# A change to a kernel

A Trainium2 kernel in raw Bass. Each change is traced through the code before it is run; then its result is given, and at the end why.

## The inputs

From the reference program:

~~~python
kernel_name = 'mk_seq_preln_d1_jaxref_r2_58f5d5'
~~~

The reference program's inputs, by name, type and shape:

~~~text
L0_attn_hidden_states: float32 [4, 1024, 1024]
L0_attn_Wq: float32 [1024, 1024]
L0_attn_bq: float32 [1024]
L0_attn_Wk: float32 [1024, 1024]
L0_attn_bk: float32 [1024]
L0_attn_Wv: float32 [1024, 1024]
L0_attn_bv: float32 [1024]
L0_ffn_weight: float32 [1024, 1024]
L0_ffn_scale_weight: float32 [1024]
L0_ffn_bias: float32 [1024]
~~~

## The kernel

This version passes the check below. Parts that the changes do not touch are left out, as marked.

~~~python
from contextlib import ExitStack
import concourse.bass as bass
from concourse import mybir
# ... lines 4 to 9 stand in the diff
P = 128
BATCH, SEQ, HID, HEADS = 4, 1024, 1024, 16
HD = HID // HEADS
PAIRS = HEADS // 2
KC = HID // P
TILES = SEQ // P
HALF = 512
QUARTER = 256
BLK = 128
STEPS = SEQ // (2 * BLK)
TOPK = 64
EPS = 1e-5
# ... lines 22 to 28 stand in the diff
GUESS_LINKS = 5
LN_LINKS = GUESS_LINKS + 3 * NEWTON
SKIP = float(1 << 20)
ROWS = BATCH * SEQ * HEADS
TOKENS = BATCH * SEQ
# ... lines 34 to 38 left out
HALF_HEADS = HEADS // 2
HALF_PAIRS = PAIRS // 2
def build(nc, rows_in, cols_in, wstream, bq, bk, bv, scale_ffn, bias_ffn, out):
    q_rows = nc.dram_tensor("q_rows", (SEQ * HEADS, HD), F32, kind="Internal").ap()
    ctx_rows = nc.dram_tensor("ctx_rows", (ROWS, HD), F32, kind="Internal").ap()
    stat_rows = nc.dram_tensor("stat_rows", (BATCH, 2, SEQ), F32, kind="Internal").ap()
    idx_dram = nc.dram_tensor("idx_dram", (BATCH, 2 * HEADS * TOPK), U32, kind="Internal").ap()
# ... lines 46 to 48 left out
    with ExitStack() as ctx:
        FIRST = TILES // 2
        def sb(name, shape, dt=F32):
            return ctx.enter_context(nc.sbuf_tensor(name, shape, dt))
        def sem(name):
            return ctx.enter_context(nc.semaphore(name))
        xT_hi, xT_lo = sb("xT_hi", [P, KC, SEQ], F32R), sb("xT_lo", [P, KC, SEQ], F32R)
        q_store = sb("q_store", [P, PAIRS, SEQ])
# ... lines 57 to 59 left out
        qT_cur = sb("qT_cur", [P, SEQ])
        q_nat = sb("q_nat", [P, TILES, P])
# ... lines 62 to 68 stand in the diff
        x_buf, x_norm = sb("x_buf", [P, 2, HID]), sb("x_norm", [P, 2, HID])
        ident = sb("ident", [P, P])
        bq_c, bk_c, bv_c = sb("bq_c", [P, PAIRS]), sb("bk_c", [P, PAIRS]), sb("bv_c", [P, PAIRS])
        bias_b = sb("bias_b", [P, HID])
        ln_stats, ln_mv = sb("ln_stats", [P, TILES, 2, 6]), sb("ln_mv", [P, TILES, 2])
        ln_var, ln_bits = sb("ln_var", [P, TILES]), sb("ln_bits", [P, TILES], U32)
        ln_rstd, ln_sq, ln_less = (sb(name, [P, TILES]) for name in ("ln_rstd", "ln_sq", "ln_less"))
        ln_minus_half = sb("ln_minus_half", [P, TILES])
        first_sum, first_neg, first_sq = (sb(name, [P, TILES - FIRST]) for name in ("first_sum", "first_neg", "first_sq"))
        zero_c = sb("zero_c", [P, 1])
        norms = sb("norms", [P, TILES, HEADS])
# ... lines 80 to 89 left out
        q_sel = sb("q_sel", [P, PAIRS, HD])
# ... lines 91 to 94 left out
        ctx_out = sb("ctx_out", [P, 2, 2, 2, HD])
        g_ctx = sb("g_ctx", [P, PAIRS, HD])
# ... lines 97 to 100 left out
        ahead_c = [q_nat[:, :, :].rearrange("p t d -> p (t d)"), qT_cur[:, :]]
        ahead_hb = [w_raw[b][:, :] for b in range(AHEAD)]
        proj = ctx.enter_context(nc.psum_tensor("proj", [P, 2, 512], F32))
        score = ctx.enter_context(nc.psum_tensor("score", [P, 1024], F32))
        turn = ctx.enter_context(nc.psum_tensor("turn", [P, 1024], F32))
        pv = ctx.enter_context(nc.psum_tensor("pv", [P, 512], F32))
        misc = ctx.enter_context(nc.psum_tensor("misc", [P, 512], F32))
        score4 = score[:, :].rearrange("p (g k) -> p g k", g=4)
        const_in = sem("const_in"); bias_in = sem("bias_in"); ident_zero = sem("ident_zero"); ident_set = sem("ident_set")
        base_set = sem("base_set"); pad_zero = sem("pad_zero"); edge_zero = sem("edge_zero")
# ... lines 111 to 123 left out
        proj_free = [sem(f"proj_free{h}") for h in range(2)]
# ... lines 125 to 131 left out
        sel_in = [sem(f"sel_in{half}") for half in range(2)]
        qh_set = sem("qh_set"); q_split = sem("q_split")
# ... lines 134 to 139 stand in the diff
        pv_free = sem("pv_free")
        inv_set = sem("inv_set")
# ... lines 142 to 152 left out
        def window(i):
            lo, hi = max(0, i * BLK - BLK // 2), min(SEQ, (i + 1) * BLK + BLK // 2)
            return lo, hi, lo - (i * BLK - BLK // 2)
        def groups(s):
            if s == 0:
                return [(0, 64, 256), (1, 0, 256)]
            if s == STEPS - 1:
                return [(0, 0, 256), (1, 0, 192)]
# ... lines 161 to 168 stand in the diff
        SCALE_AT = {(4, 1): (0,), (4, 2): (1,), (4, 3): (2,), (4, 6): (3,), (5, 1): (4,), (5, 2): (5,), (5, 3): (6,), (6, 1): (7,)}
        LO_AT = {(6, 3): (0, 1), (6, 4): (2, 3, 4), (6, 5): (5,), (6, 6): (6, 7), (7, 1): (0, 1, 2, 3), (7, 2): (4, 5, 6, 7)}
# ... lines 171 to 173 left out
        X_COUNT = 2 * TILES
        score_banks = [score[:, h * 512:h * 512 + 512] for h in range(2)]
        proj_banks, turn_banks = [proj[:, h, :] for h in range(2)], [turn[:, h * 512:h * 512 + 512] for h in range(2)]
        passed = sem("passed")
        def apart(eng):
            eng.sem_inc(passed, 1)
        block = ctx.enter_context(nc.Block())
        @block.sync
        def _(sp):
            for b in range(2):
                sp.sem_inc(q_stored[b], 16)
                sp.sem_inc(o_stored[b], 16)
            sp.sem_inc(col_in, 16)
            for t in range(TILES):
# ... lines 188 to 190 left out
                if t == 1:
                    for dst, src in ((bq_c, bq), (bk_c, bk), (bv_c, bv)):
                        sp.dma_start(dst[:, :], src).then_inc(const_in, 16)
            def load_slice(n, i):
                b, count = i % 2, n * BUFS + i // 2
                sp.wait_ge(w_split[b], count + 1)
                sp.dma_start(w_raw[b][:, :], wstream[i % SLICES]).then_inc(raw_in[b], 16)
            def store_ctx(n, hp, s):
# ... lines 199 to 204 stand in the diff
                        sp.wait_ge(rows_seen, n * TILES + 2 * j + b - 1)
                    apart(sp)
                    sp.dma_start(x_buf[:, b, :], rows_in[n * TILES + 2 * j + b + TILES]).then_inc(rows_loaded[b], 16)
            def load_column(n, k):
                sp.wait_ge(q_split, n * PAIRS + k + 1)
                apart(sp)
                sp.wait_ge(col_in, n * (16 * (KC - 1)) + 16 * k + 16)
                apart(sp)
                sp.dma_start(q_store[:, k, :],
                             cols_in[n * KC + k + KC]).then_inc(col_in, 16)
            def load_last_column(n, following):
                if following:
                    sp.wait_ge(rows_seen, n * TILES + TILES)
                    apart(sp)
                sp.dma_start(x_buf[:, 1, :], cols_in[n * KC + 2 * KC - 1]).then_inc(last_col_in, 16)
            def save_stats(n):
                sp.wait_ge(stat_set, n + 1)
                apart(sp)
# ... lines 223 to 225 left out
            def spread_stats(n):
                sp.wait_ge(stat_out, n * 32 + 32)
                apart(sp)
                sp.wait_ge(top_step, (n + 1) * (2 * TOP_LINKS))
                apart(sp)
# ... lines 231 to 252 left out
            def stores(n, hp, next_slices, following):
# ... lines 254 to 256 left out
                if hp == HALF_PAIRS:
                    if following:
                        spread_stats(n)
                    else:
# ... lines 261 to 266 stand in the diff
                if next_slices:
                    sp.wait_ge(w_split[1], n * BUFS + PAIRS // 2 + 3 + hp)
                    sp.dma_start(w_raw[1][:, :], next_slices[1]).then_inc(raw_in[1], 16)
                store_ctx(n, hp, 2)
# ... lines 271 to 276 stand in the diff
                if following:
                    load_rows(n, 0)
# ... lines 279 to 283 left out
                        sp.dma_start(q_tiles[:, 4 * h:4 * h + 4, i * P:i * P + P],
                                     q_nat[:, 4 * h:4 * h + 4, :]).then_inc(q_stored[h], 16)
# ... lines 286 to 291 stand in the diff
                    if hp < PAIRS - 2:
                        stores(n, hp, [wstream[PAIRS + 4 + 2 * hp], wstream[PAIRS + 5 + 2 * hp]], following)
# ... lines 294 to 308 left out
            def load_pair(j):
                for b in range(2):
                    sp.wait_ge(h_set, 2 * j + b + 1)
                    apart(sp)
                    load_x(2 * j + 2 + b, b)
            EARLY = (BATCH - 1) * TILES - AHEAD
# ... lines 315 to 326 left out
        def _(pool):
            for b in range(2):
                pool.sem_inc(w_split[b], 1)
                pool.sem_inc(ctx_stored[b], 16)
            pool.memset(ident[:, :], 0.0).then_inc(ident_zero, 1)
            pool.wait_ge(ident_zero, 1)
            pool.affine_select(out=ident[:, :], in_=ident[:, :], compare_op=ALU.not_equal, fill=1.0, base=0,
# ... lines 334 to 337 left out
            def split(n, i, b, count, bank=None, done=None):
                pool.wait_ge(raw_in[b], 16 * count + 16)
# ... lines 340 to 343 left out
                pool.wait_ge(w_hi_set, n * SLICES + i + 1)
# ... lines 345 to 356 left out
            def store_rows(n, half):
                pool.wait_ge(idx_set, n * 4 + 2 * half + 2)
                apart(pool)
                rows = idx_dram[n].rearrange("(g h s) -> h g s", g=2, s=TOPK)
                pool.dma_start(rows[half * HALF_HEADS:(half + 1) * HALF_HEADS], idx_out[:, :, :]).then_inc(idx_dma, 16)
            def load_columns(n, half):
                pool.wait_ge(idx_dma, n * 32 + 16 * half + 16)
                apart(pool)
                rows = idx_dram[n].rearrange("(g e r s) -> r s g e", g=2, r=2, s=TOPK)
# ... lines 366 to 448 left out
        def _(pe):
            pe.wait_ge(ident_set, 1)
            pe.wait_ge(edge_zero, 1)
            def project(b, half, bank, part):
                terms = [(w, x, k) for w, x in ((w_hi, xT_hi), (w_lo, xT_hi), (w_hi, xT_lo)) for k in range(KC)]
                for m in range(12 * part, 12 * part + 12):
                    w, x, k = terms[m]
                    mm = pe.matmul(proj[:, bank, :], w[b][:, k * P:k * P + P], x[:, k, half * HALF:half * HALF + HALF],
                                   start=(m == 0), stop=(m == 23), skip_group_check=True)
                return mm
            def project_half(n, i, half, parts=(0, 1)):
                b = i % 2
                for part in parts:
                    if part == 0:
                        if half == 0:
                            pe.wait_ge(w_split[b], n * BUFS + i // 2 + 2)
                        pe.wait_ge(proj_free[half], n * SLICES + i + 1)
                    mm = project(b, half, half, part)
                    if part == 1:
                        mm.then_inc(proj_done[half], 1)
            def project_pair(first, count, b, half, part):
                if part == 0:
                    if half == 0:
                        pe.wait_ge(w_split[b], count + 2)
                    pe.wait_ge(proj_free[b], first + half + 1)
                mm = project(b, half, b, part)
                if part == 1:
                    mm.then_inc(proj_done[b], 1)
            def turn_first(t):
                src, bank = q_store[:, t, :], (score_banks, turn_banks)[t % 2]
                pe.wait_ge(xn_set, t + 1)
                for h in range(2):
                    if t >= 2:
                        pe.wait_ge(xT_set, 2 * (t - 2) + h + 1)
                    for k in range(KC // 2):
                        c = h * HALF + k * P
                        mm = pe.transpose(bank[h][:, k * P:k * P + P], src[:, c:c + P], ident[:, :])
                    mm.then_inc(x_turned, 1)
# ... lines 487 to 492 left out
            def turn_norms(n, half):
# ... lines 494 to 496 left out
                for t in range(TILES):
                    mm = pe.transpose(score[0:HALF_HEADS, t * P:t * P + P], norms[:, t, heads], ident[:, :])
                mm.then_inc(norm_turned, 1)
            def turn_early_q(n, hp, h):
                pe.wait_ge(proj_free[hp], n * SLICES + h + 2)
# ... lines 502 to 505 left out
                apart(pe)
                for t in range(4):
                    c = h * HALF + t * P
                    last = pe.transpose(turn[:, h * 512 + t * P:h * 512 + t * P + P], q_store[:, hp, c:c + P],
                                        ident[:, :])
                last.then_inc(q_turned[h], 1)
            def project_q(n, j, norms_too=False):
# ... lines 513 to 522 left out
                else:
                    for part in range(2):
                        project_pair(n * SLICES + PAIRS, n * BUFS + PAIRS // 2, 0, 0, part)
                turn_q(n, 2 * j + 1, 1)
            def scores(u, s, first):
                if s == 0:
                    pe.wait_ge(q_split, u + 1)
                if s < 2:
                    pe.wait_ge(proj_free[1], first + s + 2)
                for qs, ks, first, stop in ((qT_hi, kT_hi, True, False), (qT_lo, kT_hi, False, False),
                                            (qT_hi, kT_lo, False, True)):
                    for b in range(2):
                        i = 2 * s + b
                        lo, hi, col = window(i)
                        for h in range(2):
                            r = slice(h * HD, h * HD + HD)
                            at = h * 512 + b * 256 + col
                            mm = pe.matmul(score[:, at:at + hi - lo], qs[r, i * BLK:i * BLK + BLK], ks[r, lo:hi],
                                           start=(first and b == 0), stop=stop, skip_group_check=True)
                mm.then_inc(scored, 1)
            def turn_p(u, s):
                for h in range(2):
                    pe.wait_ge(exp_set, 2 * (u * EVENTS + s) + h + 1)
                    if s == 0:
                        apart(pe)
                    for b in range(2):
                        for c in range(2):
                            a, z = tile_tokens(2 * s + b + c)
                            rows = z - a
                            col = h * 512 + b * 256 + c * P
                            src = col + (64 if (rows < P and c == 0) else 0)
                            mm = pe.transpose(turn[0:rows, col:col + P], probs[:, src:src + rows], ident[:, :])
# ... lines 555 to 560 stand in the diff
                        g = h * 2 + b
                        for c in range(2):
# ... lines 563 to 584 stand in the diff
                        mm = pe.matmul(score[:, h * 512:h * 512 + 512], qs[:, :], ks[:, h * 512:h * 512 + 512],
                                       start=first, stop=stop, skip_group_check=True)
                mm.then_inc(scored, 1)
            def turn_gp(u):
                pe.wait_ge(exp_set, 2 * (u * EVENTS + EVENTS))
                apart(pe)
                for j in range(TILES + 1):
                    a, z = tile_tokens(j)
                    dst = turn[0:z - a, (j - 1) * P:j * P] if 0 < j else misc[0:64, 0:P]
                    mm = pe.transpose(dst, probs[:, a:z], ident[:, :])
                mm.then_inc(p_turned, 2)
            def global_weigh(u):
                pe.wait_ge(pT_set, 2 * (u * EVENTS + EVENTS))
                pe.wait_ge(pv_free, u * EVENTS + EVENTS)
                for j in range(TILES + 1):
                    col = ((j - 1) % (TILES + 1)) * P
                    mm = pe.matmul(pv[:, 0:P], pT[:, col:col + P], v_nat[:, j, :, :].rearrange("p h d -> p (h d)"),
                                   start=(j == 0), stop=(j == TILES))
                mm.then_inc(pv_done, 1)
            def turn_lin(t, b):
# ... lines 605 to 607 left out
                for k in range(KC):
                    mm = pe.transpose(turn[:, k * P:k * P + P], x_norm[:, b, k * P:k * P + P], ident[:, :])
                mm.then_inc(lin_turned, 1)
            def linear(t, b, half):
# ... lines 612 to 617 left out
                for m, (x, w, k) in enumerate(terms):
                    mm = pe.matmul(proj[:, half, :], x[b][:, k * P:k * P + P], w[:, k, half * 512:half * 512 + 512],
                                   start=(m == 0), stop=(m == 23), skip_group_check=True)
                mm.then_inc(lin_done[half], 1)
            def turn_ahead(b):
# ... lines 623 to 627 left out
                for k in range(KC):
                    mm = pe.transpose(turn[:, k * P:k * P + P], ahead_c[b][:, k * P:k * P + P], ident[:, :])
                mm.then_inc(ahead_turned, 1)
            def linear_ahead(b, half, part):
                if part == 0:
                    if half == 0:
                        pe.wait_ge(ahead_split, b + 1)
                        pe.wait_ge(proj_free[b], BATCH * SLICES + 1)
                    else:
                        pe.wait_ge(ahead_out[b], half)
                mm = project(b, half, b, part)
                if part == 1:
                    mm.then_inc(ahead_done[b], 1)
            def attend(n, hp, following=True, last=False):
                u = n * PAIRS + hp
                first = n * SLICES + PAIRS + 2 * hp
                ahead = last and not following
                def part(k):
# ... lines 646 to 649 left out
                    else:
                        project_pair(first + 2, n * BUFS + PAIRS // 2 + 1 + hp, (k // 2) % 2, k // 4, k % 2)
# ... lines 652 to 662 stand in the diff
                turn_p(u, 0)
# ... lines 664 to 670 stand in the diff
                part(2)
                weigh(u, 1)
                turn_p(u, 2)
                scores(u, 3, first)
# ... lines 675 to 689 left out
            def opening_q(b, quarter, part):
                half, at = divmod(quarter, 2)
                if part == 0 and quarter == 0:
                    pe.wait_ge(w_split[b], 2)
                if part == 0 and at == 0:
                    pe.wait_ge(proj_free[b], half + 1)
# ... lines 696 to 698 left out
                for m in range(12 * part, 12 * part + 12):
# ... lines 700 to 702 left out
                    mm = pe.matmul(proj[:, b, at * QUARTER:at * QUARTER + QUARTER], w[b][:, k * P:k * P + P],
                                   x[:, k, quarter * QUARTER:quarter * QUARTER + QUARTER],
                                   start=(m == 0), stop=(m == 23), skip_group_check=True)
                if part == 1 and at == 1:
                    mm.then_inc(proj_done[b], 1)
# ... lines 708 to 711 left out
            def rest(n, following):
# ... lines 713 to 717 left out
                for part in range(2):
                    project_pair(n * SLICES + PAIRS, n * BUFS + PAIRS // 2, 1, 0, part)
                project_pair(n * SLICES + PAIRS, n * BUFS + PAIRS // 2, 0, 1, 0)
                turn_norms(n, 1)
                project_pair(n * SLICES + PAIRS, n * BUFS + PAIRS // 2, 0, 1, 1)
                for part in range(2):
                    project_pair(n * SLICES + PAIRS, n * BUFS + PAIRS // 2, 1, 1, part)
                pe.wait_ge(norm_rows_set, n * 2 + 2)
                apart(pe)
# ... lines 727 to 767 left out
        @block.scalar
        def _(act):
# ... lines 770 to 776 stand in the diff
                for h in range(2):
                    act.wait_ge(x_turned, 2 * t + h + 1)
                    act.copy(xT_hi[:, 4 * h:4 * h + 4, t * P:t * P + P],
                             bank[h].rearrange("p (k t) -> p k t", t=P)).then_inc(xT_hi_set, 1)
            def column_hi(n, i, half):
                k, tok = COLS[i], slice(half * HALF, half * HALF + HALF)
                act.wait_ge(col_scaled, n * KC + i + 1)
                if i == 0:
                    act.wait_ge(proj_done[1], n * SLICES + SLICES - 1 + half)
                apart(act)
                act.copy(xT_hi[:, k, tok], column(k)[:, tok]).then_inc(xT_hi_set, 1)
            def early_q_out(n, hp, h):
                act.wait_ge(proj_done[hp], n * SLICES + h + 1)
                apart(act)
                act.activation(q_store[:, hp, h * HALF:h * HALF + HALF], proj[:, hp, :], ACT.Identity,
                               bias=bq_c[:, hp:hp + 1]).then_inc(proj_free[hp], 1)
            def q_out(n, hp, h):
                act.wait_ge(proj_done[h], n * SLICES + hp + 1)
                apart(act)
                tok = slice(h * HALF, h * HALF + HALF)
                act.activation(qT_cur[:, tok], proj[:, h, :], ACT.Identity,
                               bias=bq_c[:, bass.ds(hp, 1)]).then_inc(qT_set[h], 1)
                act.activation(q_store[:, bass.ds(hp, 1), tok].rearrange("p a t -> p (a t)"), proj[:, h, :], ACT.Identity,
                               bias=bq_c[:, bass.ds(hp, 1)]).then_inc(proj_free[h], 1)
            def q_nat_out(n, hp, h):
# ... lines 802 to 804 left out
                act.copy(q_nat[:, 4 * h:4 * h + 4, :].rearrange("p t d -> p (t d)"),
                         turn[:, h * 512:h * 512 + 512]).then_inc(q_nat_set[h], 1)
            def norms_out(n, half):
                act.wait_ge(norm_turned, n * 2 + half + 1)
                act.wait_ge(top_step, n * (2 * TOP_LINKS) + half * TOP_LINKS)
                apart(act)
                act.copy(norm_rows[:, 0, :], score[0:HALF_HEADS, :]).then_inc(norm_rows_set, 1)
# ... lines 812 to 820 left out
                q_nat_out(n, 2 * j + 1, 0)
                q_nat_out(n, 2 * j + 1, 1)
# ... lines 823 to 843 stand in the diff
                    act.wait_ge(max_set, 2 * (u * EVENTS + s) + h + 1)
                    for b in range(2):
                        lo, hi, col = window(2 * s + b)
                        at, g = h * 512 + b * 256 + col, 4 * s + 2 * h + b
                        last = act.activation(probs[:, at:at + hi - lo], score[:, at:at + hi - lo], ACT.Exp,
                                              bias=neg_max[:, g:g + 1], accum_out=row_sum[:, g:g + 1])
                    last.then_inc(exp_set, 1)
            def global_exps(u):
                act.wait_ge(max_set, 2 * (u * EVENTS + EVENTS))
                g = 4 * STEPS
                act.activation(probs[:, :], score[:, :], ACT.Exp, bias=neg_max[:, g:g + 1],
                               accum_out=row_sum[:, g:g + 1]).then_inc(exp_set, 2)
            def p_out(u, s):
                for h in range(2):
                    act.wait_ge(p_turned, 2 * (u * EVENTS + s) + h + 1)
                    act.copy(pT[:, h * 512:h * 512 + 512], turn[:, h * 512:h * 512 + 512]).then_inc(pT_set, 1)
            def gp_out(u):
                act.wait_ge(p_turned, 2 * (u * EVENTS + EVENTS))
                act.copy(pT[:, 0:1024], turn[:, :])
                act.copy(pT[:, 1024:1152], misc[:, 0:P]).then_inc(pT_set, 2)
            def lin_hi(t, b):
                act.wait_ge(lin_turned, t + 1)
                act.copy(xlT_hi[b][:, :].rearrange("p (k t) -> p k t", k=KC), turn8).then_inc(lin_hi_set, 1)
            def ahead_hi(b):
                act.wait_ge(ahead_turned, b + 1)
                act.wait_ge(proj_done[b], BATCH * SLICES)
                act.copy(w_hi[b][:, :].rearrange("p (k t) -> p k t", k=KC), turn8).then_inc(ahead_hi_set, 1)
            def attend(n, hp, following=True, early=False, last=False):
# ... lines 872 to 880 left out
                def columns(place):
                    if early or last:
                        for i in HI_AT.get((hp, place), ()):
# ... lines 884 to 900 stand in the diff
                p_out(u, 2)
                exps(u, 3)
# ... lines 903 to 919 left out
            def batch(n, following):
# ... lines 921 to 930 left out
                k_hi_out(n, 0, 1)
                with act.Fori(0, PAIRS - 2) as hp:
# ... lines 933 to 939 stand in the diff
                if k > 1:
                    act.wait_ge(sums_set, k - 1)
                act.activation(spare[k % 2], q_store[:, t, :], ACT.Identity,
                               accum_out=first_sum[:, t - FIRST:t - FIRST + 1]).then_inc(sums_set, 1)
            def first_squares(t):
# ... lines 945 to 947 left out
                act.activation(spare[k % 2], q_store[:, t, :], ACT.Square, bias=first_neg[:, t - FIRST:t - FIRST + 1],
                               accum_out=first_sq[:, t - FIRST:t - FIRST + 1]).then_inc(squares_set, 1)
            for t in range(FIRST, TILES):
                first_sums(t)
            act.wait_ge(sums_set, TILES - FIRST)
# ... lines 953 to 962 left out
            for t in range(FIRST, TILES):
# ... lines 964 to 971 left out
            def store_out(t, b):
                act.wait_ge(o_set, 2 * t + 4)
                apart(act)
# ... lines 975 to 983 left out
        def _(dve):
            dve.sem_inc(pv_free, 1)
            dve.sem_inc(o_set, 2)
            for h in range(2):
                dve.sem_inc(q_squared[h], 1)
            dve.memset(idx_f[:, TOPK - 2:TOPK - 1], 0.0)
# ... lines 990 to 996 stand in the diff
            dve.tensor_tensor(q_sq[:, 2:3], zero_c[:, :], zero_c[:, :], ALU.mult)
            dve.wait_ge(pad_zero, 1)
# ... lines 999 to 1015 left out
            def roots(steps, size=1, at=0, between=None, stages=(0, 1), given=None):
                links = [1 if 0 in stages else GUESS_LINKS]
                link = link_of(steps, links, between)
                var, minus_half, bits, rstd, sq, less = (x[:, at:at + size] for x in (ln_var, ln_minus_half, ln_bits, ln_rstd,
                                                                                      ln_sq, ln_less))
                if 0 in stages:
                    dve.wait_ge(ln_step, steps + 1)
                    apart(dve)
                    if given is not None:
                        last = given()
                    else:
                        for i in range(at, at + size):
                            last = dve.bn_aggr(ln_mv[:, i, :], ln_stats[:, i, :, :].rearrange("p a b -> p (a b)"))
                    link(last)
                    dve.tensor_scalar(minus_half, ln_mv[:, at:at + size, 1], EPS, -0.5, ALU.add, ALU.mult)
                    link(dve.tensor_scalar(var, ln_mv[:, at:at + size, 1], EPS, None, ALU.add))
# ... lines 1032 to 1044 left out
            def row_moments(n, j):
                for b in range(2):
                    dve.wait_ge(rows_loaded[b], n * (8 * TILES) + 16 * j + 16)
                    apart(dve)
                    moments(x_buf[:, b, :], 2 * j + b, seen=rows_seen)
            def row_roots(n, stage):
                if stage == 0:
                    dve.wait_ge(rows_seen, n * TILES + TILES)
                    apart(dve)
                    dve.sem_inc(ln_step, 1)
                roots(FIRST_STEPS + n * LN_LINKS, TILES, stages=(stage,))
                if stage == 1:
                    dve.sem_inc(stat_set, 1)
# ... lines 1058 to 1071 left out
            def first_lo(t):
                bank = (score_banks, turn_banks)[t % 2]
                for h in range(2):
                    dve.wait_ge(xT_hi_set, 2 * t + h + 1)
                    at = (slice(None), slice(4 * h, 4 * h + 4), slice(t * P, t * P + P))
                    dve.tensor_tensor(xT_lo[at], bank[h].rearrange("p (k t) -> p k t", t=P), xT_hi[at].bitcast(F32),
                                      ALU.subtract).then_inc(xT_set, 1)
            def column_lo(n, i, half):
                k, tok = COLS[i], slice(half * HALF, half * HALF + HALF)
# ... lines 1081 to 1084 left out
            def norm_of(n, hp, h):
# ... lines 1086 to 1089 left out
                dve.tensor_reduce(norms[:, 4 * h:4 * h + 4, bass.ds(2 * hp, 2)],
                                  q_sq[:, :].rearrange("p (t h d) -> p t h d", h=2, d=HD),
                                  AX.X, ALU.add).then_inc(norm_set, 1)
                dve.wait_ge(norm_set, n * (2 * PAIRS) + 2 * hp + h + 1)
            def split_q(u, hp):
                src = q_store[:, bass.ds(hp, 1), :].rearrange("p a t -> p (a t)")
                dve.tensor_scalar(qT_hi[:, :], src, HD ** -0.5, None, ALU.mult).then_inc(qh_set, 1)
                dve.wait_ge(qh_set, u + 1)
                dve.scalar_tensor_tensor(qT_lo[:, :], src, HD ** -0.5, qT_hi[:, :].bitcast(F32),
                                         ALU.mult, ALU.subtract).then_inc(q_split, 1)
            def k_lo_out(n, hp, h):
                tok = slice(h * HALF, h * HALF + HALF)
                dve.wait_ge(k_hi_set[h], n * PAIRS + hp + 1)
                dve.scalar_tensor_tensor(kT_lo[:, tok], proj[:, 1, :], bk_c[:, bass.ds(hp, 1)],
                                         kT_hi[:, tok].bitcast(F32), ALU.add, ALU.subtract).then_inc(proj_free[1], 1)
# ... lines 1105 to 1107 left out
            def top_find(n, half, k):
                r, step = divmod(k, 3)
# ... lines 1110 to 1112 left out
                apart(dve)
                if step == 0:
                    ins = dve.max(top_val[:, :], now)
                elif step == 1:
# ... lines 1117 to 1120 left out
            def top_rows(n, half):
# ... lines 1122 to 1124 left out
                for e in range(2):
                    dve.tensor_scalar(idx_eq[:, e, :], idx_f[:, 0:top], float(e * (SEQ - 1)), None, ALU.is_equal)
# ... lines 1127 to 1130 left out
                apart(dve)
# ... lines 1132 to 1136 left out
                dve.tensor_copy(idx_out[:, 1, top:TOPK], idx_skip[:, top:TOPK]).then_inc(idx_set, 1)
                if half == 1:
# ... lines 1139 to 1144 stand in the diff
            def maxima(u, s):
                dve.wait_ge(scored, u * EVENTS + s + 1)
# ... lines 1147 to 1164 left out
            def pv_out(u, s):
# ... lines 1166 to 1168 left out
                dve.tensor_tensor(ctx_out[:, s % 2].rearrange("p b h d -> p h b d"),
                                  pv[:, 0:4 * HD].rearrange("p (h b d) -> p h b d", h=2, b=2),
                                  row_inv[:, 4 * s:4 * s + 4].rearrange("p (h b) -> p h b", h=2).unsqueeze(3)
                                  .broadcast_to([P, 2, 2, HD]), ALU.mult).then_inc(pv_free, 1)
            def pad_q(n, u, hp, half):
                dve.wait_ge(sel_in[half], (n + 1) * (16 * HALF_PAIRS))
                for h in range(2):
                    r = slice(h * HD, h * HD + HD)
                    last = dve.tensor_scalar(q_pad[r, r], q_sel[r, bass.ds(hp, 1), :].rearrange("p a d -> p (a d)"),
                                             HD ** -0.5, None, ALU.mult)
                last.then_inc(pad_set, 1)
            def g_out(n, u, hp):
                dve.wait_ge(pv_done, u * EVENTS + EVENTS)
                dve.wait_ge(inv_set, u * EVENTS + EVENTS)
                for h in range(2):
                    r = slice(h * HD, h * HD + HD)
                    last = dve.tensor_scalar(g_ctx[r, bass.ds(hp, 1), :].rearrange("p a d -> p (a d)"),
                                             pv[r, h * HD:h * HD + HD], row_inv[r, 4 * STEPS:4 * STEPS + 1], None, ALU.mult)
# ... lines 1187 to 1203 left out
            def out_ahead(b, half):
                cols = slice(half * HALF, half * HALF + HALF)
# ... lines 1206 to 1208 left out
                dve.tensor_tensor(ahead_c[b][:, cols], proj[:, b, :], ahead_hb[b][:, cols], ALU.add).then_inc(ahead_out[b], 1)
# ... lines 1210 to 1231 left out
            def attend(n, hp, half, top=(), following=True):
# ... lines 1233 to 1244 left out
                        ahead_norm(*AHEAD_AT[hp, place])
                ahead = last and not following
# ... lines 1247 to 1261 stand in the diff
                columns(2)
                pv_out(u, 1)
# ... lines 1264 to 1291 left out
                columns(5)
                if ahead:
# ... lines 1294 to 1299 stand in the diff
                columns(6)
                if not last:
# ... lines 1302 to 1314 left out
            def given_means():
                dve.wait_ge(neg_set, 1)
                dve.tensor_scalar(ln_mv[:, FIRST:TILES, 0], first_neg[:, :], -1.0, None, ALU.mult).then_inc(ln_step, 1)
            def given_variances():
                dve.wait_ge(squares_set, TILES - FIRST)
                return dve.tensor_scalar(ln_mv[:, FIRST:TILES, 1], first_sq[:, :], 1.0 / HID, None, ALU.mult)
# ... lines 1321 to 1328 left out
            roots(LN_LINKS, FIRST, at=FIRST, given=given_variances)
            first_normalise(FIRST)
            first_lo(3)
            for t in range(FIRST + 1, TILES):
                first_normalise(t)
            for t in range(FIRST, TILES):
                first_lo(t)
            dve.wait_ge(const_in, 48)
            def batch(n, following):
# ... lines 1338 to 1342 left out
                for j in range(PAIRS // 4, PAIRS // 2):
                    for i, (b, h) in enumerate(((0, 0), (0, 1), (1, 0), (1, 1))):
                        norm_of(n, 2 * j + b, h)
                        r = 4 * (j - PAIRS // 4) + i
# ... lines 1347 to 1357 stand in the diff
                attend(n, 2, 0, range(15, 21), following)
                attend(n, 3, 0, range(21, TOP_STEPS), following)
# ... lines 1360 to 1364 left out
            def lin_out(t, b, half, turn2):
                cols = slice(half * 512, half * 512 + 512)
# ... lines 1367 to 1370 left out
                dve.tensor_tensor(lin_o[:, b, cols], proj[:, half, :], lin_hb[:, b, cols], ALU.add).then_inc(o_set, 1)
# ... lines 1372 to 1383 left out
def kernel(**inputs):
# ... lines 1385 to 1394 left out
    arrays = {
        "rows": np.asarray(inputs["L0_attn_hidden_states"]).reshape(-1, P, HID),
        "cols": np.concatenate([np.asarray(inputs["L0_attn_hidden_states"]).transpose(0, 2, 1).reshape(-1, SEQ),
                                np.asarray(inputs["L0_ffn_weight"]).T]).reshape(-1, P, SEQ),
# ... lines 1399 to 1410 left out
~~~

## The check

Each version is built for the chip and then run in the instruction-level simulator with its race detector on. The run must end, and the outputs must be finite and agree with the reference within bounds. A version can fail by a data race, a semaphore race, a deadlock, NaN or inf, wrong values, a read of memory that it has not written, or a refusal by the build. The simulator fills memory that was never written with NaN and refuses most reads of bytes that still belong to an earlier tile.

## Change 1, to the kernel above

~~~diff
--- before.py
+++ after.py
@@ -4,6 +4,7 @@
 F32 = mybir.dt.float32
 F32R = mybir.dt.float32r
 U32 = mybir.dt.uint32
+U16 = mybir.dt.uint16
 ALU = mybir.AluOpType
 ACT = mybir.ActivationFunctionType
 AX = mybir.AxisListType
@@ -22,7 +23,6 @@
 SLICES = 3 * PAIRS
 BUFS = SLICES // 2
 EVENTS = STEPS + 1
-MISC = 4
 ROUNDS = BATCH + 1
 NEWTON = 3
 ROOT_GUESS = 0x5F3759DF
@@ -62,7 +62,8 @@
         q_sq = sb("q_sq", [P, SEQ // 2])
         qT_hi, qT_lo = sb("qT_hi", [P, SEQ], F32R), sb("qT_lo", [P, SEQ], F32R)
         kT_hi, kT_lo = sb("kT_hi", [P, SEQ], F32R), sb("kT_lo", [P, SEQ], F32R)
-        vT = sb("vT", [P, SEQ])
+        vT = sb("vT", [P, (TILES + 1) * P])
+        v_parts, v_turned = (sb(name, [P, TILES + 1, 2, P], U16) for name in ("v_parts", "v_turned"))
         v_nat = sb("v_nat", [P, TILES + 1, 2, HD])
         probs = sb("probs", [P, SEQ])
         pT = sb("pT", [P, SEQ + P])
@@ -134,6 +135,7 @@
         k_hi_set = [sem(f"k_hi_set{h}") for h in range(2)]
         scored = sem("scored"); max_set = sem("max_set"); exp_set = sem("exp_set")
         p_turned = sem("p_turned"); pT_set = sem("pT_set")
+        v_parted = sem("v_parted"); v_moved = sem("v_moved"); v_set = sem("v_set")
         m_turned = sem("m_turned"); m_hi_set = sem("m_hi_set"); m_set = sem("m_set")
         pad_set = sem("pad_set")
         pv_done = sem("pv_done")
@@ -161,8 +163,7 @@
             return [(None, 0, 256)]
         def tile_tokens(j):
             return max(0, P * j - 64), min(SEQ, P * j + 64)
-        V_GROUPS = [[(0, 0), (8, 128), (1, 256), (2, 384)], [(3, 0), (4, 128), (5, 256), (6, 384)], [(7, 0)]]
-        V_PIECES = [[(64, 0, TILES, 2, 0), (P, 1, 1, 2, 256)], [(P, 3, 1, 4, 0)], [(P, 7, 1, 1, 0)]]
+        V_TILES = [slice(0, TILES // 2), slice(TILES // 2, TILES + 1)]
         AHEAD_AT = {(5, 0): ("add", 0), (5, 1): ("add", 1), (5, 2): ("moments", 0), (5, 3): ("moments", 1), (5, 4): ("roots", 0),
                     (6, 0): ("roots", 1), (6, 2): ("normalise", 0), (6, 3): ("normalise", 1)}
         COLS = list(range(KC - 3)) + [KC - 1, KC - 3, KC - 2]
@@ -199,6 +200,11 @@
                 sp.wait_ge(pv_free, n * (PAIRS * EVENTS) + hp * EVENTS + s + 2)
                 sp.dma_start(ctx_tiles[:, bass.ds(n * TILES + 2 * s, 2), bass.ds(hp * P, P)],
                              ctx_out[:, s % 2].rearrange("p b h d -> p b (h d)")).then_inc(ctx_stored[s % 2], 16)
+            def turn_v(n, hp, h):
+                sp.wait_ge(v_parted, n * (2 * PAIRS) + 2 * hp + h + 2)
+                apart(sp)
+                sp.dma_start_transpose(v_turned[:, V_TILES[h], :, :].rearrange("p t s r -> p (t s) r"),
+                                       v_parts[:, V_TILES[h], :, :].rearrange("p t s c -> p (t s c)")).then_inc(v_moved, 16)
             def load_rows(n, j):
                 for b in range(2):
                     if not (isinstance(j, int) and j == 0):
@@ -261,6 +267,8 @@
                         spread_scale(n)
                         load_ahead(n)
                 store_ctx(n, hp, 0)
+                if hp < PAIRS - 1:
+                    turn_v(n, hp + 1, 0)
                 if hp == PAIRS - 1 and not following:
                     load_first()
                 store_ctx(n, hp, 1)
@@ -271,6 +279,8 @@
                 if hp == HALF_PAIRS - 1 and following:
                     save_stats(n)
                 store_ctx(n, hp, 3)
+                if hp < PAIRS - 1:
+                    turn_v(n, hp + 1, 1)
             def batch(n, following):
                 sp.wait_ge(xT_set, n * X_COUNT + X_COUNT)
                 apart(sp)
@@ -286,6 +296,8 @@
                 if following:
                     load_rows(n, 1)
                 apart(sp)
+                for h in range(2):
+                    turn_v(n, 0, h)
                 for hp in range(PAIRS):
                     if hp < KC - 1:
                         load_column(n, hp)
@@ -555,6 +567,8 @@
                     mm.then_inc(p_turned, 1)
             def weigh(u, s):
                 pe.wait_ge(pv_free, u * EVENTS + s + 1)
+                if s < 2:
+                    pe.wait_ge(v_set, 2 * u + s + 1)
                 for h in range(2):
                     pe.wait_ge(pT_set, 2 * (u * EVENTS + s) + h + 1)
                     for b in range(2):
@@ -563,22 +577,11 @@
                             mm = pe.matmul(pv[:, g * HD:g * HD + HD], pT[:, (g * 2 + c) * P:(g * 2 + c) * P + P],
                                            v_nat[:, 2 * s + b + c, h, :], start=(c == 0), stop=(c == 1))
                 mm.then_inc(pv_done, 1)
-            def turn_v(u, g, first):
-                if g == 0:
-                    pe.wait_ge(proj_free[0], first + 3)
-                else:
-                    pe.wait_ge(m_set, u * MISC + g)
-                apart(pe)
-                for j, col in V_GROUPS[g]:
-                    a, z = tile_tokens(j)
-                    mm = pe.transpose(misc[0:z - a, col:col + P], vT[:, a:z], ident[:, :])
-                mm.then_inc(m_turned, 1)
             def turn_gq(u):
-                pe.wait_ge(m_set, u * MISC + 3)
                 pe.wait_ge(pad_set, u + 1)
                 pe.transpose(misc[:, 0:P], q_pad[:, :], ident[:, :]).then_inc(m_turned, 1)
             def global_scores(u):
-                pe.wait_ge(m_set, u * MISC + 4)
+                pe.wait_ge(m_set, u + 1)
                 for qs, ks, first, stop in ((gq_hi, kT_hi, True, False), (gq_lo, kT_hi, False, False),
                                             (gq_hi, kT_lo, False, True)):
                     for h in range(2):
@@ -652,11 +655,9 @@
                 if ahead:
                     turn_ahead(0)
                 scores(u, 0, first)
-                turn_v(u, 0, first)
                 part(0)
                 if ahead:
                     turn_ahead(1)
-                turn_v(u, 1, first)
                 if ahead:
                     part(1)
                     pe.wait_ge(ahead_split, AHEAD)
@@ -664,7 +665,6 @@
                 scores(u, 1, first)
                 if not ahead:
                     part(1)
-                turn_v(u, 2, first)
                 weigh(u, 0)
                 turn_p(u, 1)
                 scores(u, 2, first)
@@ -770,7 +770,7 @@
             for h in range(2):
                 act.sem_inc(proj_free[h], 1)
             act.wait_ge(ident_set, 1)
-            act.copy(probs[:, 0:1], ident[:, 0:1])
+            act.copy(pT[:, 0:1], ident[:, 0:1])
             turn8 = turn[:, :].rearrange("p (k t) -> p k t", k=KC)
             def first_hi(t):
                 bank = (score_banks, turn_banks)[t % 2]
@@ -823,21 +823,19 @@
             def v_out(n, hp, h):
                 act.wait_ge(proj_done[0], n * SLICES + PAIRS + 2 * hp + h + 1)
                 apart(act)
-                act.activation(vT[:, h * HALF:h * HALF + HALF], proj[:, 0, :], ACT.Identity,
-                               bias=bv_c[:, bass.ds(hp, 1)]).then_inc(proj_free[0], 1)
+                act.wait_ge(v_parted, n * (2 * PAIRS) + 2 * hp + 1)
+                apart(act)
+                for at, tok in ((0, slice(0, 64)), (P, slice(64, HALF))) if h == 0 else ((HALF + 64, slice(0, HALF)),):
+                    last = act.activation(vT[:, at:at + tok.stop - tok.start], proj[:, 0, tok], ACT.Identity,
+                                          bias=bv_c[:, bass.ds(hp, 1)])
+                last.then_inc(proj_free[0], 1)
             def k_hi_out(n, hp, h):
                 act.wait_ge(proj_done[1], n * SLICES + PAIRS + 2 * hp + h + 1)
                 apart(act)
                 act.activation(kT_hi[:, h * HALF:h * HALF + HALF], proj[:, 1, :], ACT.Identity,
                                bias=bk_c[:, bass.ds(hp, 1)]).then_inc(k_hi_set[h], 1)
-            def v_nat_out(u, g):
-                act.wait_ge(m_turned, u * MISC + g + 1)
-                for rows, j, step, count, col in V_PIECES[g]:
-                    last = act.copy(v_nat[0:rows, j:j + step * (count - 1) + 1:step, :, :],
-                                    misc[0:rows, col:col + count * P].rearrange("p (t h d) -> p t h d", h=2, d=HD))
-                last.then_inc(m_set, 1)
             def gq_hi_out(u):
-                act.wait_ge(m_turned, u * MISC + MISC)
+                act.wait_ge(m_turned, u + 1)
                 act.copy(gq_hi[:, :], misc[:, 0:P]).then_inc(m_hi_set, 1)
             def exps(u, s):
                 for h in range(2):
@@ -884,17 +882,14 @@
                             column_hi(n, i, int(last))
                 if last and not following:
                     ahead_hi(0)
-                v_nat_out(u, 0)
                 exps(u, 0)
                 columns(0)
                 if last and not following:
                     ahead_hi(1)
-                v_nat_out(u, 1)
                 p_out(u, 0)
                 exps(u, 1)
                 out(0, 0)
                 columns(1)
-                v_nat_out(u, 2)
                 p_out(u, 1)
                 exps(u, 2)
                 columns(2)
@@ -933,7 +928,7 @@
                     attend(n, hp)
                 attend(n, PAIRS - 2, early=True)
                 attend(n, PAIRS - 1, following, last=True)
-            spare = [vT[:, :], qT_cur[:, :]]
+            spare = [probs[:, :], qT_cur[:, :]]
             def first_sums(t):
                 k = t - FIRST
                 act.wait_ge(first_in[t % 4], 32)
@@ -990,7 +985,9 @@
             dve.memset(idx_f[:, TOPK - 1:TOPK], float(SEQ - 1))
             dve.memset(batch_base[:, :], 0.0)
             dve.memset(zero_c[:, :], 0.0)
-            dve.memset(v_nat[HD:P, 0:TILES + 1:TILES, :, :], 0.0).then_inc(edge_zero, 1)
+            dve.sem_inc(v_parted, 1)
+            dve.memset(vT[:, HD:P], 0.0)
+            dve.memset(vT[:, SEQ + HD:SEQ + P], 0.0).then_inc(edge_zero, 1)
             dve.wait_ge(edge_zero, 1)
             dve.tensor_scalar(q_sq[:, 0:1], zero_c[:, :], EPS, -0.5, ALU.add, ALU.mult)
             dve.tensor_scalar(q_sq[:, 1:2].bitcast(U32), zero_c[:, :].bitcast(U32), 1, None, ALU.logical_shift_right)
@@ -1139,6 +1136,17 @@
                     dve.tensor_scalar(batch_base[:, :], batch_base[:, :], float(SEQ * HEADS), None, ALU.add
                                       ).then_inc(base_set, 1)
                     dve.wait_ge(base_set, n + 2)
+            def part_v(n, hp, h):
+                dve.wait_ge(proj_free[0], n * SLICES + PAIRS + 2 * hp + h + 2)
+                apart(dve)
+                tok = slice(V_TILES[h].start * P, V_TILES[h].stop * P)
+                dve.tensor_copy(v_parts[:, V_TILES[h], :, :],
+                                vT[:, tok].bitcast(U16).rearrange("p (t c s) -> p t s c", c=P, s=2)).then_inc(v_parted, 1)
+            def join_v(u, h):
+                dve.wait_ge(v_moved, 16 * (2 * u + h + 1))
+                apart(dve)
+                dve.tensor_copy(v_nat[:, V_TILES[h], :, :].rearrange("p t h d -> p (t h d)").bitcast(U16)
+                                .rearrange("p (t r s) -> p t s r", r=P, s=2), v_turned[:, V_TILES[h], :, :]).then_inc(v_set, 1)
             def gq_lo_out(u):
                 dve.wait_ge(m_hi_set, u + 1)
                 dve.tensor_tensor(gq_lo[:, :], misc[:, 0:P], gq_hi[:, :].bitcast(F32), ALU.subtract).then_inc(m_set, 1)
@@ -1247,15 +1255,19 @@
                 if ahead:
                     ahead_lo(0)
                 maxima(u, 0)
+                join_v(u, 0)
                 top_norms(0)
                 columns(0)
                 if ahead:
                     ahead_lo(1)
+                join_v(u, 1)
                 maxima(u, 1)
                 inverses(u, 0)
                 top_norms(1)
                 columns(1)
                 pv_out(u, 0)
+                if not last:
+                    part_v(n, hp + 1, 0)
                 maxima(u, 2)
                 inverses(u, 1)
                 top_norms(2)
@@ -1294,6 +1306,8 @@
                     lin_normalise(0, 0)
                     out_ahead(0, 1)
                 inverses(u, STEPS)
+                if not last:
+                    part_v(n, hp + 1, 1)
                 top_norms(5)
                 if following and hp < HALF_PAIRS - 1:
                     row_moments(n, hp + 1)
@@ -1347,11 +1361,13 @@
                         for step in range(3 * r, 3 * r + 3):
                             top_find(n, 0, step)
                 top_rows(n, 0)
+                part_v(n, 0, 0)
                 k_lo_out(n, 0, 0)
                 split_q(n * PAIRS, 0)
                 top_find(n, 1, 0)
                 top_find(n, 1, 1)
                 top_find(n, 1, 2)
+                part_v(n, 0, 1)
                 k_lo_out(n, 0, 1)
                 attend(n, 0, 0, range(3, 9), following)
                 attend(n, 1, 0, range(9, 15), following)
~~~

### Trace

**Step 1. The hunks in order.**
- `U16` is added and `MISC = 4` is removed.
- `vT` grows to 9·128 columns. New `v_parts` and `v_turned` are [128, 9, 2, 128] U16.
- New semaphores `v_parted`, `v_moved`, `v_set`. `V_TILES` is tiles 0:4 and 4:9.
- SP gains `turn_v`, a transposing DMA: two calls at the batch start, then one after `store_ctx(n, hp, 0)` and one after `store_ctx(n, hp, 3)`.
- PE: `weigh` waits on `v_set`. The transposes of `vT` through `misc` go, and the `m_set` waits are renumbered.
- ACT: the first copy goes to `pT`, `v_out` writes a padded layout, `v_nat_out` goes, and `spare` uses `probs`.
- DVE: the zero pads move to `vT`. `part_v` and `join_v` are added and called in `attend` and `batch`.

**Step 2. Layout.** Does padded `vT` match `tile_tokens`? For h=0, tokens 0..63 go to columns 0..63 and tokens 64..511 to 128..575. For h=1, column 576 onward takes tokens 512..1023, ending at 1087. The memsets fill 64..127 and 1088..1151. Tile 1 holds tokens 64..191, tile 4 holds 448..575 and tile 8 holds 960..1023, as `tile_tokens` gives. `part_v` h=0 reads columns 0..511, all from v_out h=0 and the pad. Every byte read has a writer.

**Step 3. Values through the halves.** `"p (t c s) -> p t s c"` splits each fp32 into two 16-bit planes. The transpose exchanges c with the partition, giving `v_turned[c, t, s, r] = v_parts[r, t, s, c]`. `join_v` interleaves s again. U16 integers stay below 2^24, so an ordinary copy is exact. The result is `v_nat[token, t, row]`, with zeros on the edge rows.

**Step 4. Legality.** The transpose is issued from SP with 2-byte elements, an SBUF destination and 128 partitions, which fits the Trainium skill's DMA page. Block starts at t=0 and t=4 are 0 and 2048 bytes, multiples of 32 relative to the tensor. The copies are DVE SBUF to SBUF, with partition plus three free dimensions. All the transposes shown are on SP. The builder's exact shape rule for `dma_start_transpose` is not printed.

**Step 5. `vT` and `v_parted`.** DVE adds 1 at the start, then 1 per `part_v`. For n=0, hp=0, `v_out` waits for 1. For hp=1 it waits for 3, so both earlier parts have been read before columns 0..575 are rewritten. For n=3, hp=7 it waits for 63 = 1 + 2·31. `part_v` waits for `proj_free[0]` at 24n+8+2hp+h+2: the initial 1, 24 per batch, 8 for Q, then 2hp+h+1 V evacuations. For hp=0, h=0 that is 10 and is met by exactly that `v_out`. `turn_v` waits for 2hp+h+2, that is 2 and 3 for the first pair. These counts agree.

**Step 6. Reuse of `v_parts`, `v_turned` and `v_nat`.** `part_v(n, hp+1, 0)` follows `join_v(u, 0)` on DVE, and that join's wait is meant to prove that the transpose has read its source. The next `turn_v` waits for the new part, which lies behind the join's read of `v_turned`. `weigh` at s=0 uses tiles 0..2 and waits for 2u+1. At s=1 it uses tiles 2..4 and waits for 2u+2. `join_v(u, 0)` stands behind `maxima(u, 0)`, whose `scored` increment comes from PE. PE's order against the earlier `global_weigh` lies partly in omitted lines.

**Step 7. `misc`.** `m_turned` and `m_set` now move once per u, and their waits are u+1. `turn_gq(u+1)` overwrites `misc` after `gp_out(u)` read it: `global_weigh(u)` already waited for that `pT_set`. `turn_gp(u)` overwrites it after `gq_lo_out`, because `global_scores` waited on `m_set`. The dropped waits leave no hole here.

**Step 8. Cycles of waits.** PE at `weigh(u, 0)` needs `join_v(u, 0)`, which needs SP's transpose, issued after `store_ctx` of the previous pair. That needs `pv_out` of the previous pair. At the batch start the two `turn_v` calls wait only for `part_v(n, 0, 0)` and `(n, 0, 1)`, placed before `attend(n, 0, ...)`. `part_v(n, hp+1, 0)` needs ACT's `out(0, 0)`, after `exps(u, 1)`, and DVE's `maxima(u, 1)` precedes it. No printed cycle appears. The placement of the second V projection is omitted.

**Step 9. Can `v_moved` be met by the wrong DMA?** Both halves end with `.then_inc(v_moved, 16)`, and `join_v` waits for `16 * (2 * u + h + 1)`. For u=0, SP issues h=0 once `v_parted` reaches 2 and h=1 once it reaches 3. The increment to 3 is `part_v(n, 0, 1)`, which waits only on `proj_free[0]`. Nothing between the two issues waits on `v_moved`. Then `join_v(0, 0)` waits for 16 while up to 32 increments are outstanding.

The Trainium skill's DMA page says each engine of a DMA finishes independently, and that two DMAs in flight on one semaphore can satisfy the first's wait before the first has landed. One queue does not order completions. So some increments of half 1 can stand in for missing ones of half 0, and DVE would read `v_turned[:, 0:4]` too early.

**Step 10. Does a later pair escape?** For hp=0, `turn_v(n, 1, 0)` follows `store_ctx(n, 0, 0)` and `turn_v(n, 1, 1)` follows `store_ctx(n, 0, 3)`. The waits between them concern `pv_free`, `w_split` and `v_parted`. The only printed wait for half 0's arrival is `join_v(1, 0)`, in the next `attend`, after `part_v(n, 1, 1)`. Time makes overlap unlikely, but no printed wait excludes it. By contrast, `load_column` waits `col_in` for the previous DMA before issuing another on that semaphore. The same gap recurs at the first pair of each later batch, as at u=24, where the wait is 16·49.

**Step 11. Remaining places.** `spare` on `probs` is used before any attention exponentials, and the warm-up copy moved to `pT` accordingly. Growth is 512 + 2·4608 = 9728 bytes per partition. The full total cannot be formed from the printed lines.

**Step 12. Weighing.** Layout, counts and buffer reuse hold, provided each `v_moved` wait means what it says. That condition is unsupported: two transposes on one semaphore have no ordering between their increments, and the first `join_v` waits on an intermediate value. The forecast is a semaphore race at `v_moved`. A builder rule on the transpose or space is a smaller possibility.

Verdict before the run: it fails with a semaphore race (chance of passing: 14 in 100).

### Result

The version failed with a semaphore race.

~~~text
SemaphoreRace: SP (I-210) increments semaphore 173:v_moved from 16 to 32 and is not ordered after DVE (I-6488)'s wait for it >= 16, which can be met by SP (I-205) (incremented it to 16) and also by this update: on hardware the wait may pass after either.
~~~

## Trying a fix

Step 9 found it: SP's I-205 and I-210 are the two opening `turn_v` transposes, and DVE's I-6488 is `join_v(0, 0)` waiting for `v_moved` >= 16. Each half needs its own semaphore, which also closes the first pairs of the later batches without delaying any issue.

~~~diff
--- before.py
+++ after.py
@@ -136,5 +136,6 @@
         scored = sem("scored"); max_set = sem("max_set"); exp_set = sem("exp_set")
         p_turned = sem("p_turned"); pT_set = sem("pT_set")
-        v_parted = sem("v_parted"); v_moved = sem("v_moved"); v_set = sem("v_set")
+        v_parted = sem("v_parted"); v_set = sem("v_set")
+        v_moved = [sem(f"v_moved{h}") for h in range(2)]
         m_turned = sem("m_turned"); m_hi_set = sem("m_hi_set"); m_set = sem("m_set")
         pad_set = sem("pad_set")
@@ -205,5 +206,5 @@
                 apart(sp)
                 sp.dma_start_transpose(v_turned[:, V_TILES[h], :, :].rearrange("p t s r -> p (t s) r"),
-                                       v_parts[:, V_TILES[h], :, :].rearrange("p t s c -> p (t s c)")).then_inc(v_moved, 16)
+                                       v_parts[:, V_TILES[h], :, :].rearrange("p t s c -> p (t s c)")).then_inc(v_moved[h], 16)
             def load_rows(n, j):
                 for b in range(2):
@@ -1144,5 +1145,5 @@
                                 vT[:, tok].bitcast(U16).rearrange("p (t c s) -> p t s c", c=P, s=2)).then_inc(v_parted, 1)
             def join_v(u, h):
-                dve.wait_ge(v_moved, 16 * (2 * u + h + 1))
+                dve.wait_ge(v_moved[h], 16 * u + 16)
                 apart(dve)
                 dve.tensor_copy(v_nat[:, V_TILES[h], :, :].rearrange("p t h d -> p (t h d)").bitcast(U16)
~~~

Each half now counts 16 per pair, so the wait is 16u + 16. The next transpose of that half waits through `v_parted` for a `part_v` that DVE runs after this `join_v`, so its increment is ordered after the wait. One more semaphore is used. The main risk is a hidden second fault, such as `join_v` overwriting `v_nat` before the earlier `global_weigh` has read it, whose order lies partly in omitted lines. The repair most likely passes. Chance of passing: 84 in 100.

The patched version passed the check.

The run confirms that one semaphore per half cures the fault, in the simulator and not on a chip. The patch gives up nothing of the change: both transposes of a batch's first pair may still be in flight together. "Each half needs its own semaphore" is too strong, since holding the second transpose until `join_v(u, 0)` has finished would also order the increments, at the cost of that overlap. No further place to mend shows in the printed lines.

## Why change 1 failed

An increment that a wait does not count, but that could stand in for a counted one, must be ordered after that wait or after the increments counted. The message reports the half 1 increment as not ordered after DVE's wait, and nothing orders it after half 0's increments either. The Trainium skill's DMA page gives the reason for the rule, that a DMA's engines finish independently, so two DMAs in flight can fill one count together. On a chip DVE could therefore copy stale `v_turned`. Before the change PE transposed V through `misc`, and `m_turned` and `m_set` alternated, so no DMA was involved.

The trace in hindsight. The forecast of the trace was right, and step 9 decided it. Step 10's recurrence at the first pairs of the later batches follows from the code, but the message shows only the first pair; the patched version closes both, since each half has its own semaphore. Steps 6 and 8 rested partly on left-out lines, and step 4 left the builder's transpose rule open. The patched version keeps the same transposes, layout and buffers, so its pass settles the build, space and value doubts for the simulator.

To carry over. When a wait on a semaphore asks for less than the sum of the increments made to it, check that each increment it does not count is ordered after that wait or after the increments it counts. Where neither holds, add such an order or give the DMAs that can be in flight together separate semaphores.
